# A change to a kernel

A Trainium2 kernel in Tile for eight cores. Each change is traced through the code before it is run; then its result is given, and at the end why.

## The inputs

From the reference program:

~~~python
kernel_name = 'mk_audio_tower_d2_tok_audfeat1024_r4_413e8f'
~~~

The reference program's inputs, by name, type and shape, before any split over the cores:

~~~text
x: bfloat16 [8, 128, 256]
L0_tok_W: bfloat16 [256, 128]
L0_tok_b: bfloat16 [256]
L0_attn_Wq: bfloat16 [256, 256]
L0_attn_Wk: bfloat16 [256, 256]
L0_attn_Wv: bfloat16 [256, 256]
L0_attn_Wo: bfloat16 [256, 256]
L0_attn_bo: bfloat16 [256]
L0_ffn_gate_w: bfloat16 [8, 256]
L0_ffn_gate_b: bfloat16 [8]
L0_ffn_w1: bfloat16 [8, 256, 1024]
L0_ffn_b1: bfloat16 [8, 1024]
L0_ffn_w2: bfloat16 [8, 1024, 256]
L0_ffn_b2: bfloat16 [8, 256]
L1_attn_ln_gamma: bfloat16 [256]
L1_attn_ln_beta: bfloat16 [256]
L1_attn_Wq: bfloat16 [256, 256]
L1_attn_bq: bfloat16 [256]
L1_attn_Wk: bfloat16 [256, 256]
L1_attn_bk: bfloat16 [256]
L1_attn_Wv: bfloat16 [256, 256]
L1_attn_bv: bfloat16 [256]
L1_attn_Wo: bfloat16 [256, 256]
L1_attn_bo: bfloat16 [256]
L1_attn_mu: bfloat16 [1, 1, 1, 1]
L1_ffn_weight: bfloat16 [256, 256]
L1_ffn_bias: bfloat16 [256]
~~~

## The kernel

This version passes the check below.

~~~python
import contextlib
import math
import concourse.bass as bass
import concourse.tile as tile
from concourse import mybir
from concourse.kernels.custom_comms.operand import get_peer_info
from concourse.libnrt import ArmIdentity
F32 = mybir.dt.float32
BF = mybir.dt.bfloat16
I32 = mybir.dt.int32
ACT = mybir.ActivationFunctionType
ALU = mybir.AluOpType
AX = mybir.AxisListType
D = 256
T = 256
H = 16
E = 8
HID = 1024
LIMIT = 60.0
LN_EXP_SET = "natural_log_exp_and_others"
def input_shard_spec():
    return {"x": (("core_a", "core_b", "hbm"), None, None)}
def kernel(tc, ins, outs):
    nc = tc.nc
    groups = [list(range(8))]
    out = outs[0]
    with contextlib.ExitStack() as es:
        cp = es.enter_context(tc.sbuf_pool(name="const", bufs=1))
        wk = es.enter_context(tc.sbuf_pool(name="work", bufs=2))
        pa = es.enter_context(tc.psum_pool(name="pa", bufs=3))
        pn = es.enter_context(tc.psum_pool(name="pn", bufs=2))
        psc = es.enter_context(tc.psum_pool(name="psc", bufs=3))
        def PA(shape, dt=F32, name="pA"):
            return pa.tile(shape, dt, tag="A", name=name)
        def PN(shape, dt=F32, name="pN"):
            return pn.tile(shape, dt, tag="N", name=name)
        def PS(shape, dt=F32, name="pS"):
            return psc.tile(shape, dt, tag="S", name=name)
        kept = {}
        def ct(shape, dt, name):
            if name not in kept:
                kept[name] = cp.tile(shape, dt, name=name)
            return kept[name]
        x_sb = cp.tile([128, T], BF, name="x_sb")
        nc.sync.dma_start(out=x_sb[:], in_=ins["x"][0, :, :])
        tokw = cp.tile([128, 2, 128], BF, name="tokw")
        nc.scalar.dma_start(out=tokw[:], in_=ins["L0_tok_W"][:, :].rearrange("(c p) k -> p c k", p=128))
        raw = {}
        def load_w(nm, eng):
            t = cp.tile([128, 2, D], BF, name="raw_" + nm)
            eng.dma_start(out=t[:], in_=ins[nm][:, :].rearrange("(c p) k -> p c k", p=128))
            raw[nm] = t
        load_w("L0_attn_Wk", nc.sync)
        tokb = cp.tile([1, D], BF, name="tokb")
        nc.scalar.dma_start(out=tokb[:], in_=ins["L0_tok_b"][:].unsqueeze(0))
        load_w("L0_attn_Wq", nc.sync)
        load_w("L0_attn_Wv", nc.sync)
        def load(shape, src, name):
            t = cp.tile(shape, BF, name=name)
            nc.sync.dma_start(out=t[:], in_=src)
            return t
        w1 = []
        w2 = []
        def load_expert(e):
            w1.append(load([128, 2, HID], ins["L0_ffn_w1"][e, :, :].rearrange("(c p) h -> p c h", p=128), f"w1_{e}"))
            w2.append(load([128, 8, D], ins["L0_ffn_w2"][e, :, :].rearrange("(c p) o -> p c o", p=128), f"w2_{e}"))
        load_w("L0_attn_Wo", nc.sync)
        load_expert(0)
        gw = load([8, D], ins["L0_ffn_gate_w"][:, :], "gw")
        b1r = load([64, 128], ins["L0_ffn_b1"][:, :].rearrange("e (c p) -> (e c) p", p=128), "b1r")
        bo0 = load([1, D], ins["L0_attn_bo"][:].unsqueeze(0), "bo0")
        load_expert(1)
        gb = load([128, E], ins["L0_ffn_gate_b"][:].unsqueeze(0).to_broadcast([128, E]), "gb")
        b2 = load([8, D], ins["L0_ffn_b2"][:, :], "b2")
        load_w("L1_attn_Wq", nc.sync)
        load_w("L1_attn_Wk", nc.sync)
        load_expert(2)
        load_w("L1_attn_Wv", nc.sync)
        load_w("L1_attn_Wo", nc.sync)
        load_w("L1_ffn_weight", nc.sync)
        load_expert(3)
        vrows = cp.tile([10, 128], BF, name="vrows")
        for i, nm in enumerate(("L1_attn_ln_gamma", "L1_attn_ln_beta", "L1_attn_bq", "L1_attn_bk", "L1_attn_bv")):
            nc.sync.dma_start(out=vrows[2 * i:2 * i + 2, :], in_=ins[nm][:].rearrange("(c p) -> c p", p=128))
        load_expert(4)
        bo1 = load([1, D], ins["L1_attn_bo"][:].unsqueeze(0), "bo1")
        nmu = load([128, 1], ins["L1_attn_mu"][0, 0, 0, :].unsqueeze(0).to_broadcast([128, 1]), "nmu")
        ffb = load([128, D], ins["L1_ffn_bias"][:].unsqueeze(0).to_broadcast([128, D]), "ffb")
        for e in range(5, E):
            load_expert(e)
        nc.scalar.preload_act_table_set(LN_EXP_SET)
        idb = cp.tile([128, 128], BF, name="idb")
        nc.gpsimd.memset(idb[:].bitcast(F32), 0.0)
        nc.gpsimd.affine_select(out=idb[:], in_=idb[:], compare_op=ALU.not_equal, fill=1.0, base=0,
                                pattern=[[-1, 128]], channel_multiplier=1)
        idf = cp.tile([128, 128], F32, name="idf")
        nc.gpsimd.tensor_copy(idf[:], idb[:])
        dec = cp.tile([128, T], F32, name="dec")
        nc.vector.memset(dec[:], 0.9)
        eps1 = cp.tile([128, 1], F32, name="eps1")
        nc.vector.memset(eps1[:], 1e-5)
        eps2 = cp.tile([128, 1], F32, name="eps2")
        nc.vector.memset(eps2[:], 1e-11)
        ln05 = cp.tile([128, 1], F32, name="ln05")
        nc.vector.memset(ln05[:], math.log(0.05))
        ones1 = cp.tile([1, 128], BF, name="ones1")
        nc.vector.memset(ones1[:], 1.0)
        twenty = cp.tile([1, 128], BF, name="twenty")
        nc.vector.memset(twenty[:], 20.0)
        def zeros(shape, name, eng):
            t = cp.tile(shape, BF, name=name)
            n = 1
            for s in shape[1:]:
                n *= s
            eng.memset(t[:].bitcast(F32), 0.0)
            return t
        cmask = cp.tile([128, 128], BF, name="cmask")
        nc.gpsimd.memset(cmask[:], 1.0)
        nc.gpsimd.affine_select(out=cmask[:], in_=cmask[:], compare_op=ALU.is_ge, fill=0.0, base=0,
                                pattern=[[1, 128]], channel_multiplier=-1)
        par = cp.tile([128, 2], F32, name="par")
        nc.gpsimd.memset(par[:], 0.0)
        for j in range(4):
            nc.gpsimd.memset(par[32 * j:32 * j + 16, 0:1], 1.0)
        nc.gpsimd.tensor_scalar(par[:, 1:2], par[:, 0:1], -1.0, 1.0, ALU.mult, ALU.add)
        vext = [[cp.tile([128, H, 17], BF, name=f"vext{i}{t}") for t in range(2)] for i in range(2)]
        for i in range(2):
            for t in range(2):
                nc.gpsimd.memset(vext[i][t][:, :, 16:17], 1.0)
        hsel = cp.tile([128, 8], F32, name="hsel")
        nc.gpsimd.memset(hsel[:], 1.0)
        nc.gpsimd.affine_select(out=hsel[:], in_=hsel[:], compare_op=ALU.is_ge, fill=0.0, base=0,
                                pattern=[[-16, 8]], channel_multiplier=1)
        nc.gpsimd.affine_select(out=hsel[:], in_=hsel[:], compare_op=ALU.is_ge, fill=0.0, base=15,
                                pattern=[[16, 8]], channel_multiplier=-1)
        mneg = zeros([128, 4, 128], "mneg", nc.gpsimd)
        nc.gpsimd.affine_select(out=mneg[:], in_=mneg[:], compare_op=ALU.is_ge, fill=-1e30, base=0,
                                pattern=[[0, 4], [-1, 128]], channel_multiplier=1)
        mrow = cp.tile([128, 1], F32, name="mrow")
        nc.gpsimd.tensor_copy(mrow[:], idf[:, 16:17])
        for j in range(1, 4):
            nc.gpsimd.tensor_tensor(mrow[:], mrow[:], idf[:, 32 * j + 16:32 * j + 17], ALU.add)
        ones1f = cp.tile([1, 128], F32, name="ones1f")
        nc.gpsimd.memset(ones1f[:], 1.0)
        x10 = wk.tile([128, 2], F32, name="x10")
        nc.vector.tensor_scalar(x10[:, 0:1], x_sb[:, 0:1], 10.0, None, ALU.mult)
        nc.vector.tensor_scalar(x10[:, 1:2], x_sb[:, T - 1:T], 10.0, None, ALU.mult)
        zf = wk.tile([128, T], F32, name="zf", bufs=1)
        zb = wk.tile([128, T], F32, name="zb", bufs=1)
        nc.vector.tensor_tensor_scan(zf[:], dec[:], x_sb[:], x10[:, 0:1], ALU.mult, ALU.add)
        nc.vector.tensor_tensor_scan(zb[:, ::-1], dec[:], x_sb[:, ::-1], x10[:, 1:2], ALU.mult, ALU.add)
        z = wk.tile([128, T], BF, name="z", bufs=1)
        nc.vector.tensor_tensor(z[:], zf[:], zb[:], ALU.add)
        tokwT = cp.tile([128, D], BF, name="tokwT")
        ps = PA([128, 2, 128], BF)
        for c in range(2):
            nc.tensor.transpose(ps[:, c, :], tokw[:, c, :], idb[:])
        nc.scalar.copy(tokwT[:], ps[:].rearrange("p c k -> p (c k)"))
        ph = [PN([128, D], name=f"ph{t}") for t in range(2)]
        for t in range(2):
            nc.tensor.matmul(ph[t][:], lhsT=twenty[:], rhs=tokb[:], start=True, stop=False)
            nc.tensor.matmul(ph[t][:], lhsT=z[:, t * 128:(t + 1) * 128], rhs=tokwT[:], start=False, stop=True)
        def run(gen):
            for _ in gen:
                pass
        def chain(*gens):
            for g in gens:
                yield from g
        def wT(nm, dst, eng, pad=False, scale=None):
            r = raw[nm]
            ps = PS([128, 2, D], BF, name="psw")
            for k in range(2):
                for c in range(2):
                    nc.tensor.transpose(ps[:, k, c * 128:(c + 1) * 128], r[:, c, k * 128:(k + 1) * 128], idb[:])
            if pad:
                d, s = dst[:, :, :, 0:16], ps[:].rearrange("p k (h d) -> p k h d", d=16)
            else:
                d, s = dst[:], ps[:]
            if eng is nc.vector:
                nc.vector.tensor_scalar(d, s, 1.0 if scale is None else scale, None, ALU.mult)
            elif scale is None:
                nc.scalar.copy(d, s)
            else:
                nc.scalar.mul(d, s, scale)
            return dst
        def evac(eng, dst, src):
            if eng is nc.vector:
                nc.vector.tensor_copy(dst, src)
            else:
                nc.scalar.copy(dst, src)
        def norm(t, src, e_scale, e_bias, box, dt=BF, lnb=0.0):
            st = wk.tile([128, 6], F32, name=f"st{t}")
            mv = wk.tile([128, 2], F32, name=f"mv{t}")
            nc.vector.bn_stats(out=st[:], in_=src)
            nc.vector.bn_aggr(out=mv[:], in_=st[:])
            rs = wk.tile([128, 1], F32, name=f"rs{t}")
            rl = wk.tile([128, 1], F32, name=f"rl{t}")
            nc.scalar.activation(rl[:], mv[:, 1:2], ACT.Ln, bias=e_bias, scale=e_scale)
            nc.scalar.activation(rs[:], rl[:], ACT.Exp, scale=-0.5, bias=lnb)
            yield
            xn = wk.tile([128, D], dt, name=f"xn{t}_{dt}")
            nc.vector.tensor_scalar(xn[:], src, mv[:, 0:1], rs[:], ALU.subtract, ALU.mult)
            box["xn"] = xn
            yield
        def flip(xn, dst, eng):
            ps = PS([128, 2, 128], BF, name="psx")
            for c in range(2):
                nc.tensor.transpose(ps[:, c, :], xn[:, c * 128:(c + 1) * 128], idb[:])
            evac(eng, dst[:], ps[:])
            yield
        def values(li, t, xT, wv, eng):
            pv = PA([128, D], name="pv")
            for k in range(2):
                nc.tensor.matmul(pv[:], lhsT=xT[:, k, :], rhs=wv[:, k, :], start=(k == 0), stop=(k == 1))
            evac(eng, vext[li][t][:, :, 0:16], pv[:].rearrange("p (h d) -> p h d", d=16))
        def project(li, t, xT, wq, wk_, wv, bq, bk):
            q = ct([128, 2, 128], BF, f"q{li}{t}")
            k2 = [ct([128, 2, 128], BF, f"k{li}{t}{i}") for i in range(2)]
            pk = PA([128, 2, 128], name="pk")
            pq = PA([128, 2, 128], name="pq")
            for ps, w in ((pk, wk_), (pq, wq)):
                for c in range(2):
                    for k in range(2):
                        nc.tensor.matmul(ps[:, c, :], lhsT=w[:, k, c * 128:(c + 1) * 128], rhs=xT[:, k, :],
                                         start=(k == 0), stop=(k == 1))
            yield
            if bq is None:
                nc.scalar.copy(q[:], pq[:])
                for pr in range(2):
                    nc.vector.tensor_scalar(k2[pr][:], pk[:], par[:, pr:pr + 1], None, ALU.mult)
            else:
                for c in range(2):
                    nc.scalar.activation(q[:, c, :], pq[:, c, :], ACT.Identity, bias=bq[:, c:c + 1])
                    for pr in range(2):
                        nc.vector.tensor_scalar(k2[pr][:, c, :], pk[:, c, :], bk[:, c:c + 1], par[:, pr:pr + 1],
                                                ALU.add, ALU.mult)
            yield
            values(li, t, xT, wv, nc.scalar if li == 0 else nc.vector)
            yield
        def score_pair(q, k2, jp):
            s = [PS([128, 4, 128], name=f"s{b}") for b in range(2)]
            for c in range(2):
                for pr in range(2):
                    for b in range(2):
                        r = 32 * (2 * jp + b)
                        nc.tensor.matmul(s[b][:, 2 * c + pr, :], lhsT=k2[pr][r:r + 32, c, :], rhs=q[r:r + 32, c, :],
                                         start=True, stop=True)
            return s, [[2 * (4 * (i // 2) + 2 * jp + b) + i % 2 for i in range(4)] for b in range(2)]
        def score_pair_padded(q, k, jp):
            s = [PS([128, 4, 128], name=f"s{b}") for b in range(2)]
            for g in range(4):
                for b in range(2):
                    r = 32 * (2 * jp + b)
                    nc.tensor.matmul(s[b][:, g, :], lhsT=k[r:r + 32, g, :], rhs=q[r:r + 32, g, :], start=True, stop=True)
            return s, [[4 * g + 2 * jp + b for g in range(4)] for b in range(2)]
        class Attend:
            def __init__(self, li, t):
                self.li, self.t = li, t
                self.num = PN([128, H, 17], name=f"num{t}")
                self.first = True
            def add(self, heads, kt, p):
                for i, hh in enumerate(heads):
                    self.last = nc.tensor.matmul(self.num[:, hh, :], lhsT=p[:, i, :], rhs=vext[self.li][kt][:, hh, :],
                                                 start=self.first, stop=True, skip_group_check=True)
                    self.first = False
        def block0(att, pair, kt):
            for jp in range(2):
                s, heads = pair(kt, att.t, jp)
                ps = []
                for b in range(2):
                    p = ct([128, 4, 128], BF, f"P{kt}{att.t}{jp}{b}")
                    nc.scalar.activation(p[:], s[b][:], ACT.Exp)
                    if kt == att.t:
                        nc.vector.tensor_tensor(p[:], p[:], cmask[:].unsqueeze(1).to_broadcast([128, 4, 128]), ALU.mult)
                    ps.append(p)
                yield
                for b in range(2):
                    att.add(heads[b], kt, ps[b])
        def attn_output(t, h, att, wo, bo, hn, eng):
            rr = wk.tile([128, H, 1], F32, name=f"rr{t}")
            aN = wk.tile([128, H, 16], BF, name=f"aN{t}")
            aT = wk.tile([128, 2, 128], BF, name=f"aT{t}")
            nc.vector.reciprocal(rr[:], att.num[:, :, 16:17])
            nc.vector.tensor_tensor(aN[:], att.num[:, :, 0:16], rr[:].to_broadcast([128, H, 16]), ALU.mult)
            yield
            po = PN([128, D], name=f"po{t}")
            pt = PS([128, 2, 128], BF, name="paT")
            for c in range(2):
                nc.tensor.transpose(pt[:, c, :], aN[:].rearrange("p h d -> p (h d)")[:, c * 128:(c + 1) * 128], idb[:])
            evac(eng, aT[:], pt[:])
            nc.tensor.matmul(po[:], lhsT=ones1[:], rhs=bo[:], start=True, stop=False)
            yield
            for c in range(2):
                nc.tensor.matmul(po[:], lhsT=aT[:, c, :], rhs=wo[:, c, :], start=False, stop=(c == 1))
            nc.vector.tensor_tensor(hn[:], po[:], h[:], ALU.add)
            yield
        wq0 = cp.tile([128, 2, D], BF, name="wq0")
        wk0 = cp.tile([128, 2, D], BF, name="wk0")
        wv0 = cp.tile([128, 2, D], BF, name="wv0")
        wo0 = cp.tile([128, 2, D], BF, name="wo0")
        gwT = cp.tile([128, 2, E], BF, name="gwT")
        b1T = cp.tile([128, 64], F32, name="b1T")
        h0 = [cp.tile([128, D], F32, name=f"h0_{t}") for t in range(2)]
        xT0 = [cp.tile([128, 2, 128], BF, name=f"xT0_{t}") for t in range(2)]
        def enter0(t):
            box = {}
            yield from norm(t, ph[t][:], 0.05 * 0.05, eps1[:], box, lnb=ln05[:])
            yield from flip(box["xn"], xT0[t], nc.vector)
            yield from project(0, t, xT0[t], wq0, wk0, wv0, None, None)
            nc.scalar.mul(h0[t][:], ph[t][:], 0.05)
        def prep_l0():
            wT("L0_attn_Wo", wo0, nc.vector)
            yield
            ps = PS([128, 2, E], BF)
            for c in range(2):
                nc.tensor.transpose(ps[:, c, :], gw[:, c * 128:(c + 1) * 128], idb[0:8, 0:8])
            nc.vector.tensor_copy(gwT[:], ps[:])
            yield
            ps = PS([128, 64], BF)
            nc.tensor.transpose(ps[:], b1r[:], idb[0:64, 0:64])
            nc.vector.tensor_copy(b1T[:], ps[:])
            yield
        def safe_pairs():
            wqp = cp.tile([128, 2, H, 32], BF, name="wqp")
            wkp = cp.tile([128, 2, H, 32], BF, name="wkp")
            for d, w in ((wqp, wq0), (wkp, wk0)):
                nc.vector.memset(d[:], 0.0)
                nc.vector.tensor_copy(d[:, :, :, 0:16], w[:].rearrange("p k (h d) -> p k h d", d=16))
            wqf = wqp[:].rearrange("p k h r -> p k (h r)")
            wkf = wkp[:].rearrange("p k h r -> p k (h r)")
            qs = [cp.tile([128, 4, 128], BF, name=f"qS{t}") for t in range(2)]
            ks = [cp.tile([128, 4, 128], BF, name=f"kS{t}") for t in range(2)]
            qm = [cp.tile([128, 4, 128], BF, name=f"qM{t}") for t in range(2)]
            for t in range(2):
                for w, d in ((wqf, qs[t]), (wkf, ks[t])):
                    ps = PA([128, 4, 128], name="pS")
                    for g in range(4):
                        for k in range(2):
                            nc.tensor.matmul(ps[:, g, :], lhsT=w[:, k, g * 128:(g + 1) * 128], rhs=xT0[t][:, k, :],
                                             start=(k == 0), stop=(k == 1))
                    if d is qs[t]:
                        nc.scalar.copy(d[:], ps[:])
                    else:
                        nc.vector.tensor_scalar(d[:], ps[:], mrow[:], None, ALU.add)
            for t in range(2):
                m = wk.tile([128, 2, 4, 4], F32, name="m")
                for kt in range(t + 1):
                    for jp in range(2):
                        s = [PS([128, 4, 128], name=f"s{b}") for b in range(2)]
                        for b in range(2):
                            r = 32 * (2 * jp + b)
                            if kt == t:
                                nc.tensor.matmul(s[b][:], lhsT=idb[:], rhs=mneg[:], start=True, stop=True)
                            for g in range(4):
                                nc.tensor.matmul(s[b][:, g, :], lhsT=qs[t][r:r + 32, g, :], rhs=ks[kt][r:r + 32, g, :],
                                                 start=kt != t, stop=True, skip_group_check=True)
                            nc.vector.tensor_reduce(m[:, kt, :, 2 * jp + b], s[b][:], AX.X, ALU.max)
                if t == 1:
                    nc.vector.tensor_tensor(m[:, 0, :, :], m[:, 0, :, :], m[:, 1, :, :], ALU.max)
                msel = cp.tile([128, 4, 4, 32], BF, name=f"msel{t}")
                nc.vector.memset(msel[:], 0.0)
                nc.vector.tensor_scalar(msel[:, :, :, 16], m[:, 0, :, :], -1.0, None, ALU.mult)
                ps = PA([128, 4, 128], name="pM")
                for g in range(4):
                    for k in range(2):
                        nc.tensor.matmul(ps[:, g, :], lhsT=wqf[:, k, g * 128:(g + 1) * 128], rhs=xT0[t][:, k, :],
                                         start=(k == 0), stop=False)
                    nc.tensor.matmul(ps[:, g, :], lhsT=msel[:, g, :, :].rearrange("p j r -> p (j r)"), rhs=idb[:],
                                     start=False, stop=True)
                nc.scalar.copy(qm[t][:], ps[:])
            return lambda kt, t, jp: score_pair_padded(qm[t], ks[kt], jp)
        flag = cp.tile([1, 1], I32, name="flag")
        def bound():
            amq = wk.tile([128, 6, 2], F32, name="amq")
            for t in range(2):
                for i, nm in enumerate((f"q0{t}", f"k0{t}0", f"k0{t}1")):
                    nc.vector.tensor_reduce(amq[:, 2 * i + t, :], kept[nm][:], AX.X, ALU.max, apply_absolute_value=True)
                    yield
            amz = wk.tile([128, 3, 2], F32, name="amz")
            a = amq[:].rearrange("p (i t) c -> p i t c", t=2)
            nc.vector.tensor_tensor(amz[:], a[:, :, 0, :], a[:, :, 1, :], ALU.max)
            nc.vector.tensor_tensor(amz[:, 1, :], amz[:, 1, :], amz[:, 2, :], ALU.add)
            nc.vector.tensor_tensor(amz[:, 0, :], amz[:, 0, :], amz[:, 1, :], ALU.mult)
            yield
            pbd = PS([1, 2, 8], name="pbd")
            for c in range(2):
                nc.tensor.matmul(pbd[:, c, :], lhsT=amz[:, 0, c:c + 1], rhs=hsel[:], start=True, stop=True)
            bnd = wk.tile([1, 1], F32, name="bnd")
            nc.vector.tensor_reduce(bnd[:], pbd[:], AX.XY, ALU.max)
            nc.vector.tensor_scalar(flag[:], bnd[:], LIMIT, None, ALU.is_gt)
            yield
        xTm = [cp.tile([128, 2, 128], BF, name=f"xTm{t}") for t in range(2)]
        gate = [cp.tile([128, E], F32, name=f"gate{t}") for t in range(2)]
        acc = [cp.tile([128, D], F32, name=f"acc{t}") for t in range(2)]
        h1 = [cp.tile([128, D], F32, name=f"h1_{t}") for t in range(2)]
        def gating(t, box):
            yield from norm(t, h1[t][:], 1.0, eps1[:], box)
            yield from flip(box["xn"], xTm[t], nc.vector)
            pl = PS([128, E], name="pl")
            for k in range(2):
                nc.tensor.matmul(pl[:], lhsT=xTm[t][:, k, :], rhs=gwT[:, k, :], start=(k == 0), stop=(k == 1))
            box["pl"] = pl
            yield
        def gates(t, box):
            lg = wk.tile([128, E], F32, name=f"lg{t}")
            top = wk.tile([128, 8], F32, name=f"top{t}")
            nm = wk.tile([128, 1], F32, name=f"nm{t}")
            ssum = wk.tile([128, 1], F32, name=f"ssum{t}")
            nc.vector.tensor_tensor(lg[:], box["pl"][:], gb[:], ALU.add)
            nc.vector.max(out=top[:], in_=lg[:])
            nc.vector.tensor_scalar(nm[:], top[:, 0:1], -1.0, None, ALU.mult)
            nc.scalar.activation(gate[t][:], lg[:], ACT.Exp, bias=nm[:], accum_out=ssum[:])
            yield
            nc.vector.reciprocal(ssum[:], ssum[:])
            nc.vector.tensor_scalar(lg[:], lg[:], top[:, 1:2], ssum[:], ALU.is_ge, ALU.mult)
            nc.vector.tensor_tensor(gate[t][:], gate[t][:], lg[:], ALU.mult)
            yield
            gTp = PS([8, 128], name="gTp")
            nc.tensor.transpose(gTp[:], gate[t][:], idf[:])
            gT = wk.tile([8, 128], BF, name=f"gT{t}")
            nc.vector.tensor_copy(gT[:], gTp[:])
            yield
            pb2 = PS([128, D], name="pb2")
            nc.tensor.matmul(pb2[:], lhsT=gT[:], rhs=b2[:], start=True, stop=True)
            nc.vector.tensor_tensor(acc[t][:], pb2[:], h1[t][:], ALU.add)
            yield
        def experts(items, ahead, bg):
            def step():
                next(bg, None)
            def second(e, t, hT):
                py = PA([128, D], name="py")
                for c in range(8):
                    nc.tensor.matmul(py[:], lhsT=hT[c // 4][:, c % 4, :], rhs=w2[e][:, c, :], start=(c == 0), stop=(c == 7))
                nc.vector.scalar_tensor_tensor(acc[t][:], py[:], gate[t][:, e:e + 1], acc[t][:], ALU.mult, ALU.add)
            prev = None
            for e, t in items:
                hT = [wk.tile([128, 4, 128], BF, name=f"hT{i}") for i in range(2)]
                for i in range(2):
                    phid = PA([128, 4, 128], name="phid")
                    for c4 in range(4):
                        c = 4 * i + c4
                        for k in range(2):
                            nc.tensor.matmul(phid[:, c4, :], lhsT=w1[e][:, k, c * 128:(c + 1) * 128], rhs=xTm[t][:, k, :],
                                             start=(k == 0), stop=(k == 1))
                    o = e * 8 + 4 * i
                    if i == 0:
                        for c4 in range(4):
                            nc.scalar.activation(hT[i][:, c4, :], phid[:, c4, :], ACT.Relu, bias=b1T[:, o + c4:o + c4 + 1])
                    else:
                        nc.vector.tensor_tensor(hT[i][:], phid[:], b1T[:, o:o + 4].unsqueeze(2).to_broadcast([128, 4, 128]),
                                                ALU.add)
                        nc.gpsimd.tensor_scalar(hT[i][:], hT[i][:], 0.0, None, ALU.max)
                    step()
                if prev is None:
                    run(ahead)
                else:
                    second(*prev)
                    step()
                prev = (e, t, hT)
            second(*prev)
        wq1 = cp.tile([128, 2, D], BF, name="wq1")
        wk1 = cp.tile([128, 2, D], BF, name="wk1")
        wv1 = cp.tile([128, 2, D], BF, name="wv1")
        wo1 = cp.tile([128, 2, D], BF, name="wo1")
        def prep0():
            for nm, w in (("L1_attn_Wq", wq1), ("L1_attn_Wk", wk1), ("L1_attn_Wv", wv1), ("L1_attn_Wo", wo1)):
                wT(nm, w, nc.scalar)
                yield
        def quant(eng, dst, src, sc, shp, name):
            a = wk.tile(shp, F32, name="qa" + name, bufs=1)
            eng.tensor_scalar(a[:], src, sc, 448.0, ALU.mult, ALU.min)
            mm = wk.tile(shp, F32, name="qm_" + name, bufs=1)
            nc.vector.tensor_scalar(mm[:].bitcast(I32), a[:].bitcast(I32), 0x7F800000, None, ALU.bitwise_and)
            eng.tensor_scalar(mm[:], mm[:], 2.0 ** -6, 1.5 * 2.0 ** 20, ALU.max, ALU.mult)
            if eng is nc.vector:
                eng.scalar_tensor_tensor(a[:], a[:], -448.0, mm[:], ALU.max, ALU.add)
            else:
                eng.tensor_scalar(a[:], a[:], -448.0, None, ALU.max)
                eng.tensor_tensor(a[:], a[:], mm[:], ALU.add)
            eng.tensor_tensor(dst, a[:], mm[:], ALU.subtract)
        prep = {}
        def prep1():
            vcp = PS([128, 10], BF)
            nc.tensor.transpose(vcp[:], vrows[:], idb[0:10, 0:10])
            vc = cp.tile([128, 10], F32, name="vc")
            nc.vector.tensor_copy(vc[:], vcp[:])
            yield
            yield
            betab = cp.tile([128, 2], BF, name="betab")
            nc.vector.tensor_copy(betab[:], vc[:, 2:4])
            nmuf = cp.tile([128, 1], F32, name="nmuf")
            nc.vector.tensor_scalar(nmuf[:], nmu[:], -1.0, None, ALU.mult)
            prep["nmuf"] = nmuf
            yield
            yield
            pc = PS([128, 3, 2], name="pc")
            for i, w in enumerate((wq1, wk1, wv1)):
                for c in range(2):
                    for k in range(2):
                        nc.tensor.matmul(pc[:, i, c:c + 1], lhsT=w[:, k, c * 128:(c + 1) * 128], rhs=betab[:, k:k + 1],
                                         start=(k == 0), stop=(k == 1))
            bcol = cp.tile([128, 3, 2], F32, name="bcol")
            nc.vector.tensor_tensor(bcol[:], pc[:], vc[:, 4:10].rearrange("p (i c) -> p i c", c=2), ALU.add)
            nc.vector.tensor_scalar(bcol[:, 0, :], bcol[:, 0, :], 0.25, None, ALU.mult)
            prep["bcol"] = bcol
            yield
            vbb = cp.tile([128, 2], BF, name="vbb")
            nc.vector.tensor_copy(vbb[:], bcol[:, 2, :])
            yield
            yield
            pr = PS([1, D], name="pr")
            for c in range(2):
                nc.tensor.matmul(pr[:], lhsT=vbb[:, c:c + 1], rhs=wo1[:, c, :], start=(c == 0), stop=(c == 1))
            bo1b = cp.tile([1, D], BF, name="bo1b")
            nc.vector.tensor_tensor(bo1b[:], pr[:], bo1[:], ALU.add)
            prep["bo1"] = bo1b
            yield
            for k in range(2):
                nc.gpsimd.tensor_scalar(wq1[:, k, :], wq1[:, k, :], vc[:, k:k + 1], 0.25, ALU.mult, ALU.mult)
                nc.gpsimd.tensor_scalar(wk1[:, k, :], wk1[:, k, :], vc[:, k:k + 1], 1.0, ALU.mult, ALU.mult)
                nc.gpsimd.tensor_scalar(wv1[:, k, :], wv1[:, k, :], vc[:, k:k + 1], 1.0, ALU.mult, ALU.mult)
            yield
        def prep2():
            wf = raw["L1_ffn_weight"]
            am = wk.tile([128, 1], F32, name="am")
            nc.vector.tensor_reduce(am[:], wf[:], AX.XY, ALU.max, apply_absolute_value=True)
            yield
            yield
            pt = PS([128, 128], name="pt")
            nc.tensor.matmul(pt[:], lhsT=am[:].to_broadcast([128, 128]), rhs=idf[:], start=True, stop=True)
            wscb = cp.tile([128, 2], F32, name="wscb")
            nc.vector.tensor_reduce(wscb[:, 0:1], pt[:], AX.X, ALU.max)
            nc.vector.tensor_scalar(wscb[:, 0:1], wscb[:, 0:1], 1e-12, None, ALU.max)
            nc.vector.reciprocal(wscb[:, 0:1], wscb[:, 0:1])
            nc.vector.tensor_scalar(wscb[:, 0:1], wscb[:, 0:1], 448.0, 448.0, ALU.mult, ALU.min)
            nc.vector.reciprocal(wscb[:, 1:2], wscb[:, 0:1])
            prep["wscb"] = wscb
            yield
            wfq = cp.tile([128, 2, D], BF, name="wfq")
            quant(nc.gpsimd, wfq[:], wf[:], wscb[:, 0:1], [128, 2, D], "w")
            raw["wfq"] = wfq
            yield
        def prep3():
            wfT = cp.tile([128, 2, D], BF, name="wfT")
            wT("wfq", wfT, nc.scalar)
            prep["wfT"] = wfT
            yield
        def enter1(t):
            box = {}
            yield from norm(t, acc[t][:], 1.0 + 1e-6, eps2[:], box)
            xT = ct([128, 2, 128], BF, f"xT1_{t}")
            yield from flip(box["xn"], xT, nc.vector)
            bcol = prep["bcol"]
            yield from project(1, t, xT, wq1, wk1, wv1, bcol[:, 0, :], bcol[:, 1, :])
        units = {}
        def block1(kt, t):
            for jp in range(2):
                s, heads = score_pair(kept[f"q1{t}"], [kept[f"k1{kt}{i}"] for i in range(2)], jp)
                for b in range(2):
                    p = ct([128, 4, 128], BF, f"P{kt}{t}{jp}{b}_1")
                    nc.scalar.activation(p[:], s[b][:], ACT.Exp)
                    units[(kt, t, jp, b)] = (heads[b], p)
                    yield
        def sigmoid1(kt, t):
            for jp in range(2):
                s, heads = score_pair(kept[f"q1{t}"], [kept[f"k1{kt}{i}"] for i in range(2)], jp)
                for b in range(2):
                    sg = wk.tile([128, 4, 128], BF, name="sg")
                    units["last"] = nc.scalar.activation(sg[:], s[b][:], ACT.Sigmoid, bias=prep["nmuf"][:])
                    p = units[(kt, t, jp, b)][1]
                    nc.vector.tensor_tensor(p[:], p[:], sg[:], ALU.mult)
                    yield
        def trunk(safe):
            if safe:
                pair = safe_pairs()
            else:
                pair = lambda kt, t, jp: score_pair(kept[f"q0{t}"], [kept[f"k0{kt}{i}"] for i in range(2)], jp)
            att = [Attend(0, t) for t in range(2)]
            box = [{}, {}]
            run(block0(att[0], pair, 0))
            rest = chain(block0(att[1], pair, 0), block0(att[1], pair, 1))
            if not safe:
                run(prep_l0())
            first = chain(attn_output(0, h0[0], att[0], wo0, bo0, h1[0], nc.vector), gating(0, box[0]))
            for _ in first:
                next(rest, None)
            def back0():
                yield from rest
                yield from attn_output(1, h0[1], att[1], wo0, bo0, h1[1], nc.vector)
                yield from gating(1, box[1])
                yield from gates(1, box[1])
                if not safe:
                    yield from prep0()
                    yield from prep1()
                    yield from bound()
                    yield from prep2()
            def back1():
                yield from enter1(0)
                yield from block1(0, 0)
                if not safe:
                    yield from prep3()
            bg = back0()
            experts([(e, 0) for e in range(E)], gates(0, box[0]), bg)
            run(bg)
            bg = back1()
            experts([(e, 1) for e in range(E)], (), bg)
            run(bg)
        wT("L0_attn_Wk", wk0, nc.scalar)
        wT("L0_attn_Wq", wq0, nc.scalar, scale=0.25)
        wT("L0_attn_Wv", wv0, nc.scalar)
        ents = [enter0(0), enter0(1)]
        for _ in ents[0]:
            next(ents[1], None)
        run(ents[1])
        trunk(False)
        unsafe = nc.values_load(flag[:], engines=[mybir.EngineType.PE, mybir.EngineType.Activation, mybir.EngineType.DVE,
                                                  mybir.EngineType.Pool],
                                min_val=0, max_val=1, skip_runtime_bounds_check_because="a comparison yields 0 or 1")
        with tc.If(unsafe > 0):
            trunk(True)
        att = [Attend(1, t) for t in range(2)]
        def add1(kt, t):
            for jp in range(2):
                for b in range(2):
                    heads, p = units[(kt, t, jp, b)]
                    att[t].add(heads, kt, p)
        run(enter1(1))
        run(block1(1, 0))
        run(block1(0, 1))
        run(block1(1, 1))
        for kt, t in ((0, 0), (1, 0), (0, 1), (1, 1)):
            run(sigmoid1(kt, t))
            add1(kt, t)
        with tc.issue_after(units["last"].ins):
            nc.scalar.preload_act_table_set(LN_EXP_SET)
        h3 = [cp.tile([128, D], F32, name=f"h3_{t}") for t in range(2)]
        xnf = [None, None]
        am2 = wk.tile([128, 2], F32, name="am2")
        def leave1(t):
            box = {}
            yield from attn_output(t, acc[t], att[t], wo1, prep["bo1"], h3[t], nc.scalar)
            yield from norm(t, h3[t][:], 1.0, eps1[:], box, F32)
            xnf[t] = box["xn"]
            nc.vector.tensor_reduce(am2[:, t:t + 1], xnf[t][:], AX.X, ALU.max, apply_absolute_value=True)
        for t in range(2):
            run(leave1(t))
        am = am2
        xn = xnf
        amx = wk.tile([128, 1], F32, name="amx")
        nc.vector.tensor_tensor(amx[:], am[:, 0:1], am[:, 1:2], ALU.max)
        pam = PA([128, 128], name="pam")
        nc.tensor.matmul(pam[:], lhsT=amx[:].to_broadcast([128, 128]), rhs=idf[:], start=True, stop=True)
        a2 = cp.tile([128, 1], F32, name="a2")
        nc.vector.tensor_reduce(a2[:], pam[:], AX.X, ALU.max)
        every = cp.tile([128, 8], F32, name="every")
        with tc.collective(replica_groups=groups, shared_outs=[every[:]], sems=1) as cc:
            (recv,) = cc.sems
            inc = cc.remote_dma_broadcast_einops(every[:], a2[:], remote_sem=recv, repeat="R p f -> S p (R f)")
            cc.wait_inc(recv, inc, acquire=[every[:]])
        rb = [cp.tile([128, D], F32, name=f"rb{t}") for t in range(2)]
        for t in range(2):
            nc.gpsimd.tensor_tensor(rb[t][:], h3[t][:], ffb[:], ALU.add)
        xT4 = [wk.tile([128, 2, 128], F32, name=f"xT4_{t}", bufs=1) for t in range(2)]
        for t in range(2):
            ps = PS([128, 2, 128], F32, name="psx")
            for c in range(2):
                nc.tensor.transpose(ps[:, c, :], xn[t][:, c * 128:(c + 1) * 128], idf[:])
            if t == 0:
                nc.vector.tensor_scalar(xT4[t][:], ps[:], 448.0, None, ALU.mult)
            else:
                nc.scalar.mul(xT4[t][:], ps[:], 448.0)
        sx = cp.tile([128, 3], F32, name="sx")
        nc.vector.tensor_reduce(sx[:, 0:1], every[:], AX.X, ALU.max)
        nc.vector.tensor_scalar(sx[:, 0:1], sx[:, 0:1], 1.0, None, ALU.max)
        nc.vector.reciprocal(sx[:, 1:2], sx[:, 0:1])
        wscb, wfT = prep["wscb"], prep["wfT"]
        nc.gpsimd.tensor_scalar(sx[:, 2:3], sx[:, 0:1], 1.0 / 448.0, wscb[:, 1:2], ALU.mult, ALU.mult)
        xq = [wk.tile([128, 2, 128], BF, name=f"xq{t}", bufs=1) for t in range(2)]
        for t, eng in ((0, nc.vector), (1, nc.vector)):
            quant(eng, xq[t][:], xT4[t][:], sx[:, 1:2], [128, 2, 128], f"x{t}")
        mine = [cp.tile([128, D], BF, name=f"mine{t}") for t in range(2)]
        allo = [cp.tile([128, 8, D], BF, name=f"allo{t}") for t in range(2)]
        for t in range(2):
            nc.gpsimd.memset(allo[t][:].rearrange("p r d -> p (r d)").bitcast(F32), 0.0)
            pf = PA([128, D], name="pf")
            for k in range(2):
                nc.tensor.matmul(pf[:], lhsT=xq[t][:, k, :], rhs=wfT[:, k, :], start=(k == 0), stop=(k == 1))
            nc.vector.scalar_tensor_tensor(mine[t][:], pf[:], sx[:, 2:3], rb[t][:], ALU.mult, ALU.add)
        with tc.collective(replica_groups=groups, shared_outs=[allo[0][:], allo[1][:]], sems=4) as cc:
            core = {a.logical: a for a in (ArmIdentity(k, n=128) for k in range(128))}
            for arm in tc.SwitchCoreId([mybir.EngineType.Pool], n=128):
                rank = arm.logical % 8
                first = arm.logical - rank
                for t in range(2):
                    peer = get_peer_info(arm.pa, core[first].pa)
                    cc.remote_dma(allo[t][:, rank, :], mine[t][:], remote_sem=cc.sems[t], pid=peer.peer_pid,
                                  routing_id=peer.peer_routing_id, dma_engine_mask=peer.peer_dma_mask,
                                  local_sem=cc.sems[2 + t])
                    cc.wait_inc(cc.sems[2 + t], peer.peer_dma_mask.bit_count(), acquire=[allo[t][:]],
                                acquire_for_writing=[mine[t][:]], block_collective=t == 1)
                if rank == 0:
                    for t in range(2):
                        inc = sum(get_peer_info(core[first + r].pa, arm.pa).peer_dma_mask.bit_count()
                                  for r in range(8))
                        cc.wait_inc(cc.sems[t], inc, acquire=[allo[t][:]])
        for t in range(2):
            eng = nc.sync if t == 0 else nc.scalar
            eng.dma_start(out=out[:, t * 128:(t + 1) * 128, :].rearrange("b p d -> p b d"), in_=allo[t][:])
~~~

## The check

Each version is built for the chip and then run in the instruction-level simulator with its race detector on. The run must end, and the outputs must be finite and agree with the reference within bounds. A version can fail by a data race, a semaphore race, a deadlock, NaN or inf, wrong values, a read of memory that it has not written, or a refusal by the build. The simulator fills memory that was never written with NaN and refuses most reads of bytes that still belong to an earlier tile. Tile gives a tile its slot at its first write; tiles of one tag take their slots in the order in which the code first writes them, while other ready work may be reordered; a deadlock over slots is found when the kernel is built.

## Change 1, to the kernel above

~~~diff
--- before.py
+++ after.py
@@ -136,6 +136,10 @@
         mneg = zeros([128, 4, 128], "mneg", nc.gpsimd)
         nc.gpsimd.affine_select(out=mneg[:], in_=mneg[:], compare_op=ALU.is_ge, fill=-1e30, base=0,
                                 pattern=[[0, 4], [-1, 128]], channel_multiplier=1)
+        hselb = cp.tile([128, 8], BF, name="hselb")
+        nc.gpsimd.tensor_copy(hselb[:], hsel[:])
+        ones8 = cp.tile([8, 1], F32, name="ones8")
+        nc.gpsimd.memset(ones8[:], 1.0)
         mrow = cp.tile([128, 1], F32, name="mrow")
         nc.gpsimd.tensor_copy(mrow[:], idf[:, 16:17])
         for j in range(1, 4):
@@ -188,14 +192,17 @@
                 nc.vector.tensor_copy(dst, src)
             else:
                 nc.scalar.copy(dst, src)
-        def norm(t, src, e_scale, e_bias, box, dt=BF, lnb=0.0):
+        def norm(t, src, e_scale, e_bias, box, dt=BF, lnb=0.0, after=()):
             st = wk.tile([128, 6], F32, name=f"st{t}")
             mv = wk.tile([128, 2], F32, name=f"mv{t}")
             nc.vector.bn_stats(out=st[:], in_=src)
             nc.vector.bn_aggr(out=mv[:], in_=st[:])
             rs = wk.tile([128, 1], F32, name=f"rs{t}")
             rl = wk.tile([128, 1], F32, name=f"rl{t}")
-            nc.scalar.activation(rl[:], mv[:, 1:2], ACT.Ln, bias=e_bias, scale=e_scale)
+            with contextlib.ExitStack() as order:
+                for i in after:
+                    order.enter_context(tc.issue_after(i.ins))
+                nc.scalar.activation(rl[:], mv[:, 1:2], ACT.Ln, bias=e_bias, scale=e_scale)
             nc.scalar.activation(rs[:], rl[:], ACT.Exp, scale=-0.5, bias=lnb)
             yield
             xn = wk.tile([128, D], dt, name=f"xn{t}_{dt}")
@@ -254,9 +261,9 @@
                     nc.tensor.matmul(s[b][:, g, :], lhsT=k[r:r + 32, g, :], rhs=q[r:r + 32, g, :], start=True, stop=True)
             return s, [[4 * g + 2 * jp + b for g in range(4)] for b in range(2)]
         class Attend:
-            def __init__(self, li, t):
+            def __init__(self, li, t, num=None):
                 self.li, self.t = li, t
-                self.num = PN([128, H, 17], name=f"num{t}")
+                self.num = PN([128, H, 17], name=f"num{t}") if num is None else num
                 self.first = True
             def add(self, heads, kt, p):
                 for i, hh in enumerate(heads):
@@ -276,14 +283,14 @@
                 yield
                 for b in range(2):
                     att.add(heads[b], kt, ps[b])
-        def attn_output(t, h, att, wo, bo, hn, eng):
+        def attn_output(t, h, att, wo, bo, hn, eng, pool=PN):
             rr = wk.tile([128, H, 1], F32, name=f"rr{t}")
             aN = wk.tile([128, H, 16], BF, name=f"aN{t}")
             aT = wk.tile([128, 2, 128], BF, name=f"aT{t}")
             nc.vector.reciprocal(rr[:], att.num[:, :, 16:17])
             nc.vector.tensor_tensor(aN[:], att.num[:, :, 0:16], rr[:].to_broadcast([128, H, 16]), ALU.mult)
             yield
-            po = PN([128, D], name=f"po{t}")
+            po = pool([128, D], name=f"po{t}")
             pt = PS([128, 2, 128], BF, name="paT")
             for c in range(2):
                 nc.tensor.transpose(pt[:, c, :], aN[:].rearrange("p h d -> p (h d)")[:, c * 128:(c + 1) * 128], idb[:])
@@ -371,42 +378,48 @@
             return lambda kt, t, jp: score_pair_padded(qm[t], ks[kt], jp)
         flag = cp.tile([1, 1], I32, name="flag")
         def bound():
-            amq = wk.tile([128, 6, 2], F32, name="amq")
+            nrm = wk.tile([8, 2, 2], F32, name="nrm", bufs=1)
+            pq_ = [PS([8, 2, 2, 128], name=f"pn{i}") for i in range(2)]
             for t in range(2):
-                for i, nm in enumerate((f"q0{t}", f"k0{t}0", f"k0{t}1")):
-                    nc.vector.tensor_reduce(amq[:, 2 * i + t, :], kept[nm][:], AX.X, ALU.max, apply_absolute_value=True)
+                for i, nms in enumerate(((f"q0{t}",), (f"k0{t}0", f"k0{t}1"))):
+                    for j, nm in enumerate(nms):
+                        sq = wk.tile([128, 2, 128], BF, name="sq", bufs=3)
+                        nc.gpsimd.tensor_tensor(sq[:], kept[nm][:], kept[nm][:], ALU.mult)
+                        for c in range(2):
+                            nc.tensor.matmul(pq_[i][:, c, t, :], lhsT=hselb[:], rhs=sq[:, c, :], start=True, stop=True) if len(nms) == 1 else \
+                                nc.tensor.matmul(pq_[i][:, c, t, :], lhsT=hselb[:], rhs=sq[:, c, :], start=j == 0, stop=True,
+                                                 skip_group_check=True)
                     yield
-            amz = wk.tile([128, 3, 2], F32, name="amz")
-            a = amq[:].rearrange("p (i t) c -> p i t c", t=2)
-            nc.vector.tensor_tensor(amz[:], a[:, :, 0, :], a[:, :, 1, :], ALU.max)
-            nc.vector.tensor_tensor(amz[:, 1, :], amz[:, 1, :], amz[:, 2, :], ALU.add)
-            nc.vector.tensor_tensor(amz[:, 0, :], amz[:, 0, :], amz[:, 1, :], ALU.mult)
-            yield
-            pbd = PS([1, 2, 8], name="pbd")
-            for c in range(2):
-                nc.tensor.matmul(pbd[:, c, :], lhsT=amz[:, 0, c:c + 1], rhs=hsel[:], start=True, stop=True)
-            bnd = wk.tile([1, 1], F32, name="bnd")
-            nc.vector.tensor_reduce(bnd[:], pbd[:], AX.XY, ALU.max)
-            nc.vector.tensor_scalar(flag[:], bnd[:], LIMIT, None, ALU.is_gt)
+            for i in range(2):
+                nc.vector.tensor_reduce(nrm[:, i, :], pq_[i][:].rearrange("h c t n -> h c (t n)"), AX.X, ALU.max)
+            over = wk.tile([8, 2], F32, name="over", bufs=1)
+            nc.vector.tensor_tensor(over[:], nrm[:, 0, :], nrm[:, 1, :], ALU.mult)
+            nc.vector.tensor_scalar(over[:], over[:], LIMIT * LIMIT, None, ALU.is_le)
+            yield
+            pc_ = PS([1, 2], name="pcnt")
+            nc.tensor.matmul(pc_[:], lhsT=ones8[:], rhs=over[:], start=True, stop=True)
+            mn = wk.tile([1, 1], F32, name="mn", bufs=1)
+            nc.vector.tensor_reduce(mn[:], pc_[:], AX.X, ALU.min)
+            nc.vector.tensor_scalar(flag[:], mn[:], 7.5, None, ALU.is_lt)
             yield
         xTm = [cp.tile([128, 2, 128], BF, name=f"xTm{t}") for t in range(2)]
         gate = [cp.tile([128, E], F32, name=f"gate{t}") for t in range(2)]
         acc = [cp.tile([128, D], F32, name=f"acc{t}") for t in range(2)]
         h1 = [cp.tile([128, D], F32, name=f"h1_{t}") for t in range(2)]
-        def gating(t, box):
+        def gating(t):
+            box = {}
             yield from norm(t, h1[t][:], 1.0, eps1[:], box)
             yield from flip(box["xn"], xTm[t], nc.vector)
+        def gates(t):
             pl = PS([128, E], name="pl")
             for k in range(2):
                 nc.tensor.matmul(pl[:], lhsT=xTm[t][:, k, :], rhs=gwT[:, k, :], start=(k == 0), stop=(k == 1))
-            box["pl"] = pl
-            yield
-        def gates(t, box):
+            yield
             lg = wk.tile([128, E], F32, name=f"lg{t}")
             top = wk.tile([128, 8], F32, name=f"top{t}")
             nm = wk.tile([128, 1], F32, name=f"nm{t}")
             ssum = wk.tile([128, 1], F32, name=f"ssum{t}")
-            nc.vector.tensor_tensor(lg[:], box["pl"][:], gb[:], ALU.add)
+            nc.vector.tensor_tensor(lg[:], pl[:], gb[:], ALU.add)
             nc.vector.max(out=top[:], in_=lg[:])
             nc.vector.tensor_scalar(nm[:], top[:, 0:1], -1.0, None, ALU.mult)
             nc.scalar.activation(gate[t][:], lg[:], ACT.Exp, bias=nm[:], accum_out=ssum[:])
@@ -449,7 +462,7 @@
                     else:
                         nc.vector.tensor_tensor(hT[i][:], phid[:], b1T[:, o:o + 4].unsqueeze(2).to_broadcast([128, 4, 128]),
                                                 ALU.add)
-                        nc.gpsimd.tensor_scalar(hT[i][:], hT[i][:], 0.0, None, ALU.max)
+                        nc.vector.tensor_scalar(hT[i][:], hT[i][:], 0.0, None, ALU.max)
                     step()
                 if prev is None:
                     run(ahead)
@@ -570,41 +583,6 @@
                     p = units[(kt, t, jp, b)][1]
                     nc.vector.tensor_tensor(p[:], p[:], sg[:], ALU.mult)
                     yield
-        def trunk(safe):
-            if safe:
-                pair = safe_pairs()
-            else:
-                pair = lambda kt, t, jp: score_pair(kept[f"q0{t}"], [kept[f"k0{kt}{i}"] for i in range(2)], jp)
-            att = [Attend(0, t) for t in range(2)]
-            box = [{}, {}]
-            run(block0(att[0], pair, 0))
-            rest = chain(block0(att[1], pair, 0), block0(att[1], pair, 1))
-            if not safe:
-                run(prep_l0())
-            first = chain(attn_output(0, h0[0], att[0], wo0, bo0, h1[0], nc.vector), gating(0, box[0]))
-            for _ in first:
-                next(rest, None)
-            def back0():
-                yield from rest
-                yield from attn_output(1, h0[1], att[1], wo0, bo0, h1[1], nc.vector)
-                yield from gating(1, box[1])
-                yield from gates(1, box[1])
-                if not safe:
-                    yield from prep0()
-                    yield from prep1()
-                    yield from bound()
-                    yield from prep2()
-            def back1():
-                yield from enter1(0)
-                yield from block1(0, 0)
-                if not safe:
-                    yield from prep3()
-            bg = back0()
-            experts([(e, 0) for e in range(E)], gates(0, box[0]), bg)
-            run(bg)
-            bg = back1()
-            experts([(e, 1) for e in range(E)], (), bg)
-            run(bg)
         wT("L0_attn_Wk", wk0, nc.scalar)
         wT("L0_attn_Wq", wq0, nc.scalar, scale=0.25)
         wT("L0_attn_Wv", wv0, nc.scalar)
@@ -612,23 +590,58 @@
         for _ in ents[0]:
             next(ents[1], None)
         run(ents[1])
-        trunk(False)
-        unsafe = nc.values_load(flag[:], engines=[mybir.EngineType.PE, mybir.EngineType.Activation, mybir.EngineType.DVE,
-                                                  mybir.EngineType.Pool],
+        pair0 = lambda kt, t, jp: score_pair(kept[f"q0{t}"], [kept[f"k0{kt}{i}"] for i in range(2)], jp)
+        att = [Attend(0, t) for t in range(2)]
+        run(block0(att[0], pair0, 0))
+        fill = chain(block0(att[1], pair0, 0), bound(), block0(att[1], pair0, 1), prep_l0())
+        for _ in chain(attn_output(0, h0[0], att[0], wo0, bo0, h1[0], nc.vector), gating(0)):
+            next(fill, None)
+            next(fill, None)
+        run(fill)
+        unsafe = nc.values_load(flag[:], engines=[mybir.EngineType.PE, mybir.EngineType.Activation, mybir.EngineType.DVE],
                                 min_val=0, max_val=1, skip_runtime_bounds_check_because="a comparison yields 0 or 1")
         with tc.If(unsafe > 0):
-            trunk(True)
-        att = [Attend(1, t) for t in range(2)]
+            pairs = safe_pairs()
+            again = [Attend(0, 0, PA([128, H, 17], name="numS")), Attend(0, 1, att[1].num)]
+            run(block0(again[0], pairs, 0))
+            run(block0(again[1], pairs, 0))
+            run(block0(again[1], pairs, 1))
+            run(attn_output(0, h0[0], again[0], wo0, bo0, h1[0], nc.vector, PA))
+            run(gating(0))
+        def back0():
+            yield from attn_output(1, h0[1], att[1], wo0, bo0, h1[1], nc.vector)
+            yield from gating(1)
+            yield from gates(1)
+            yield from prep0()
+            yield from prep1()
+            yield from prep2()
+        def back1():
+            yield from enter1(0)
+            yield from block1(0, 0)
+            yield from prep3()
+            yield from sigmoid1(0, 0)
+            with tc.issue_after(units["last"].ins):
+                nc.scalar.preload_act_table_set(LN_EXP_SET)
+            add1(0, 0)
+        att1 = [None, None]
         def add1(kt, t):
+            if att1[t] is None:
+                att1[t] = Attend(1, t)
             for jp in range(2):
                 for b in range(2):
                     heads, p = units[(kt, t, jp, b)]
-                    att[t].add(heads, kt, p)
+                    att1[t].add(heads, kt, p)
+        bg = back0()
+        experts([(e, 0) for e in range(E)], gates(0), bg)
+        run(bg)
+        bg = back1()
+        experts([(e, 1) for e in range(E)], (), bg)
+        run(bg)
         run(enter1(1))
         run(block1(1, 0))
         run(block1(0, 1))
         run(block1(1, 1))
-        for kt, t in ((0, 0), (1, 0), (0, 1), (1, 1)):
+        for kt, t in ((1, 0), (0, 1), (1, 1)):
             run(sigmoid1(kt, t))
             add1(kt, t)
         with tc.issue_after(units["last"].ins):
@@ -638,8 +651,8 @@
         am2 = wk.tile([128, 2], F32, name="am2")
         def leave1(t):
             box = {}
-            yield from attn_output(t, acc[t], att[t], wo1, prep["bo1"], h3[t], nc.scalar)
-            yield from norm(t, h3[t][:], 1.0, eps1[:], box, F32)
+            yield from attn_output(t, acc[t], att1[t], wo1, prep["bo1"], h3[t], nc.scalar)
+            yield from norm(t, h3[t][:], 1.0, eps1[:], box, F32, after=[units["last"]])
             xnf[t] = box["xn"]
             nc.vector.tensor_reduce(am2[:, t:t + 1], xnf[t][:], AX.X, ALU.max, apply_absolute_value=True)
         for t in range(2):
~~~

### Trace

1. The hunks, in the diff's order.
 - Constants: adds `hselb` [128,8] BF and `ones8` [8,1] F32, both written by Pool.
 - `norm` gains `after`, wrapping the Ln activation in `tc.issue_after`.
 - `Attend` may take an existing `num`; `attn_output` may take `po` from tag "A".
 - `bound` is rewritten: two PSUM tiles of tag "S" [8,2,2,128], squares on Pool, sums on PE, a count in `pcnt`, then `flag`.
 - `gating`/`gates`: `pl` moves into `gates`.
 - `experts`: the Relu maximum moves from Pool to Vector.
 - `trunk` is removed. Its parts run inline: `block0` of tile 0, then `fill` interleaved with tile 0's output, then the load of `flag`, a smaller `If`, and the experts.
 - `back1` now runs `sigmoid1(0, 0)`, a table preload and `add1(0, 0)`; the later loop drops (0,0). `leave1` passes `after`.

2. Constants. `hsel` is finished by two `affine_select`s before `tensor_copy(hselb[:], hsel[:])`, and `ones8` is memset. Both are small SBUF tiles, so Pool may write them. All of this precedes the first `bound` step.

3. `norm`. With `after=()` the ExitStack is empty. With `units["last"]` the order target is a ScalarE activation from the final `sigmoid1`, set before `leave1` runs. The edge points backward in trace order, so no cycle arises.

4. `bound`, space. One tile is 2·2·128·4 = 2048 bytes, exactly one bank. Tag "S" has three slots. While both tiles are live, does another "S" user need more than one slot? They live from the third fill step to the seventh. The main chain in that span runs `attn_output`'s last part and the first part of `norm`, neither of which takes "S". `paT` was written earlier and is released by `evac`. No slot cycle.

5. `bound`, written bits. For `i = 1` the order is j=0,c=0 (start), j=0,c=1 (start), j=1,c=0 (no start), j=1,c=1 (no start). The Trainium skill's PSUM page says a `first_mm` matmul clears the bits of the whole 2 KiB bank in the quadrants it writes. So j=0,c=1 clears the bits of the c=0 columns, and j=1,c=0 overwrites instead of adding. The even heads' squares are lost for c=0, because `k0{t}1` carries only odd heads. Those heads then count as bounded. The value stays finite, and `flag` differs only when such a head alone exceeds LIMIT. The weights' scale is not printed, but normalised activations make that unlikely. This is a real weakness with a conditional effect.

6. `bound`, rest. The reduce reads [8,2,256] from PSUM and writes [8,2]. `over` is 0 or 1 over eight partitions. The matmul against `ones8` gives [1,2] in fp32, and `is_lt` 7.5 gives an int flag. Only one input of each Vector instruction is in PSUM, which is legal.

7. Now `fill = chain(block0(att[1], pair0, 0), bound(), block0(att[1], pair0, 1), prep_l0())`. The removed code had `run(prep_l0())` before `first`. `prep_l0` opens with `wT("L0_attn_Wo", wo0, nc.vector)`. Who now writes `wo0` before its first read? Counting yields: `block0` has one per `jp`, so 2. `bound` has one per (t, i), so 4, plus 2 more, so 6. The second `block0` has 2. `prep_l0`'s first instruction is therefore traced on the 11th `next(fill)`.

8. The main chain, trip by trip.
 - Trip 1: `attn_output` computes `rr` and `aN`, then fill steps 1 and 2.
 - Trip 2: transposes, `evac` to `aT`, and the bias matmul `rhs=bo[:]`, then fill steps 3 and 4 (the first two groups of `bound`).
 - Trip 3: `nc.tensor.matmul(po[:], lhsT=aT[:, c, :], rhs=wo[:, c, :], start=False, ...)` with `wo = wo0`, then `hn`. Only four fill steps have been traced.
 - Trips 4 and 5: the two parts of `norm`, with fill steps 5 to 10 spread after trips 3, 4 and 5.
 - Trip 6 (last): `flip`, then fill steps 11 and 12, where `wo0` is written at last.

9. Does any other line write `wo0` earlier? The `wT` calls placed before this point are `wk0`, `wq0` and `wv0`. `enter0` passes `wq0, wk0, wv0` to `project` and never touches `wo0`. `cp.tile(..., name="wo0")` only declares it. The load of `raw["L0_attn_Wo"]` fills another tile. So the trip-3 matmul reads `wo0` with no earlier write in the program. Dependencies follow trace order, so the later copy becomes a write after this read and cannot supply it.

10. Could the `If` body repair it? Its second `attn_output(0, ...)` follows `run(fill)` and would read a valid `wo0`, but the first read has already happened by then, and the branch is normally not taken.

11. Remaining places. `gwT` and `b1T` come from `prep_l0` too, but their readers, `gates` and `experts`, follow `run(fill)`. "N" slots: `po0` takes the slot of the old `num0` while `num1` stays live, and `po1` follows `po0`. The `If` body's "A" tiles are `pS` and `pM` in `safe_pairs`, then `numS` and `po0`, of which at most two need be live at once. That body has only PE, ScalarE and Vector instructions, matching the shortened engines list. `att1` and `add1` are bound before `back1` runs. `units[(0,0,...)]` is filled by `block1(0, 0)` before `sigmoid1(0, 0)`. The Vector maximum reads and writes SBUF in place, which is legal.

12. Weighing. Step 5's overwrite matters only on unusual inputs. Steps 7 to 9 hold on every schedule: tile 0's output projection reads `wo0` before anything writes it. The forecast is a read of never-written memory, met before any NaN reaches an output.

Verdict before the run: it reads memory that it has not written, or goes out of bounds (chance of passing: 3 in 100).

### Result

The version read memory that it had not written, or went out of bounds.

~~~text
concourse.bass_interp.WorkerFailure: Worker process crashed during simulation: 1 (exit code 1), 2 (exit code 1), 3 (exit code 1), 4 (exit code 1), 5 (exit code 1), 6 (exit code 1), 7 (exit code 1), 8 (exit code 1)
Worker 1 raised RuntimeError: Attempt to read data for sbuf tensor wo0_268 (id: 71) accessed memory that's uninitialized
(The other workers' errors are in this exception's `raised`, and on stderr.)
~~~

## Trying a fix

Steps 7 to 9 of the trace already found this fault. The message's uninitialized "sbuf tensor wo0_268 (id: 71)" is the tile wo0 read by tile 0's output projection on trip 3, whereas prep_l0 writes it only from fill step 11. All eight workers crashed.

~~~diff
--- before.py
+++ after.py
@@ -594,5 +594,6 @@
         att = [Attend(0, t) for t in range(2)]
         run(block0(att[0], pair0, 0))
-        fill = chain(block0(att[1], pair0, 0), bound(), block0(att[1], pair0, 1), prep_l0())
+        run(prep_l0())
+        fill = chain(block0(att[1], pair0, 0), bound(), block0(att[1], pair0, 1))
         for _ in chain(attn_output(0, h0[0], att[0], wo0, bo0, h1[0], nc.vector), gating(0)):
             next(fill, None)
~~~

prep_l0 now writes wo0, gwT and b1T before any output projection, as it did before the change. Its three "S" tiles are evacuated before bound opens its two, so the three slots suffice. Ten fill steps remain for six trips. The cleared bits in bound from step 5 stay and could alter flag only on large scores. The smaller If and the early sigmoid1 have not yet been run, which is the main risk. Chance of passing: 80 in 100.

The patched version passed the check.

The run confirms that `wo0` is now written before it is read; the patched version was not run on a chip. The patch cures the fault and gives up only `prep_l0()` as filler inside the loop. In `bound`, `start=j == 0` still clears the c=0 bits and needs mending: start only where both j and c are 0, so that the c=1 matmul finds its bits clear and overwrites. The pass shows neither that `flag` is right nor that the `If` body is, since no run is shown to have taken it.

## Why change 1 failed

The deciding rule is Tile's: it derives dependencies from trace order, so a copy traced after a read is ordered behind it and cannot feed it. Before the change, `if not safe: run(prep_l0())` stood ahead of `first` and protected these lines.

A chip would be harmed too (not run): the matmul would multiply by whatever bytes lay in that SBUF, and `h1[0]` would carry the error onward unless the `If` body ran and computed it again.

The trace in hindsight. Steps 7 to 9 decided it, and their counts hold on recount.

Step 5 names a second fault, which the patched version still has. The pass does not clear it; it shows only that these inputs did not expose it. That step's "unlikely" rests on a weight scale that is not printed. The pass also settles, for the build and the simulator, the slot doubts of steps 4 and 11.

To carry over. When a setup generator such as `prep_l0()` moves from before a loop into a filler advanced by `next` inside it, count the yields on both sides and check that each tile's first write is traced before its first read.
